# A change to a kernel

A Trainium2 kernel in raw Bass. Each change is traced through the code before it is run; then its result is given, and at the end why.

## The inputs

The reference program's inputs, by name, type and shape:

~~~text
L0_attn_h_t: float32 [8, 1024, 256]
L0_attn_W_DQ: float32 [256, 32]
L0_attn_b_DQ: float32 [32]
L0_attn_W_UQ: float32 [32, 1024]
L0_attn_b_UQ: float32 [1024]
L0_attn_W_DKV: float32 [256, 32]
L0_attn_b_DKV: float32 [32]
L0_attn_W_UK: float32 [32, 1024]
L0_attn_b_UK: float32 [1024]
L0_attn_W_UV: float32 [32, 1024]
L0_attn_b_UV: float32 [1024]
L0_attn_W_QR: float32 [32, 256]
L0_attn_b_QR: float32 [256]
L0_attn_W_KR: float32 [256, 32]
L0_attn_b_KR: float32 [32]
L0_attn_W_O: float32 [1024, 256]
L0_attn_b_O: float32 [256]
L0_ffn_g_info: float32 [12, 2, 256]
L0_ffn_W_qkv: float32 [256, 768]
L0_ffn_W_proj: float32 [256, 256]
L0_ffn_b_proj: float32 [256]
~~~

## The kernel

This version passes the check below. Parts that the changes do not touch are left out, as marked.

~~~python
import concourse.bass as bass
from concourse import mybir
from contextlib import ExitStack
F32 = mybir.dt.float32
F32R = mybir.dt.float32r
ALU = mybir.AluOpType
ACT = mybir.ActivationFunctionType
AX = mybir.AxisListType
B, S, D = 8, 1024, 256
HA, CA, DK = 8, 32, 128
HB, DB, REG = 16, 16, 5
P = 128
NC = S // P
HALF = S // 2
KD = D // P
QA_, QB_ = HA // 4, HB // 4
GA, GB = 2 * QA_, 2 * QB_
GROUPS = GA + GB
BIG = float(2.0 ** 60)
SCALE_A = float((DK + CA) ** -0.5)
SCALE_B = float(DB ** -0.5)
# ... lines 22 to 24 left out
A_MAX_ROWS = A_DIMS + 2
A_ROWS = A_MAX_ROWS + 2 * HA
B_DIMS = 3 * DB
B_MAX_ROWS = B_DIMS + 2
B_ROWS = B_MAX_ROWS + 2
STEPS_A, STEPS_B = GA * NC, GB * NC
STEPS = STEPS_A + STEPS_B
PARTS = 4
STORES = ("cq", "qk0", "kt0", "kb", "qk1", "kt1", "qk2", "qk3")
RING = 4
COS_PARTS = 8
# ... lines 36 to 42 stand in the diff
    return [("m" + kind, g, a, c, kh, e) for c in range(4) for a in range(2) for kh in range(2) for e in range(2)]
def heads_of(kind, g):
    return (g // 2, g % 2) if kind == "a" else (g % QB_, g // QB_)
# ... lines 46 to 66 left out
        at = s.index(("kt0", b, 0) if more else ("qk0", b, 0))
# ... lines 68 to 89 left out
def place(s, at, kind, nxt):
    units = max_units(kind, nxt)
    for i in range(NC):
# ... lines 93 to 100 left out
        elif len(s) == STEPS_B:
# ... lines 102 to 111 left out
def jobs_b(more):
    s = [[[] for _ in range(PARTS)] for _ in range(STEPS_B)]
    for g in range(GB):
        if g + 1 < GB:
# ... lines 116 to 121 stand in the diff
    for c in range(NC):
        s[RV_AT + c // 2][2].append(("rv", c))
    for c, at in enumerate((45, 47, 53, 55)):
        s[at][2].append(("po", c))
    for g in range(GB):
        if g + 2 < GB:
            place(s, g * NC, "b", g + 2)
        elif more:
            place(s, g * NC, "a", g + 2 - GB)
    return s
def jobs_a(first):
    s = [[[] for _ in range(PARTS)] for _ in range(STEPS_A)]
    for g in range(GA):
        if g + 1 == GA:
# ... lines 136 to 143 stand in the diff
            place(s, g * NC, "b", g + 2 - GA)
# ... lines 145 to 154 stand in the diff
    used, at, turn = list(used), {}, 0
    for j, of in jobs:
        bank = 2 if j[0] == "rv" else turn % of
        at[j] = bank, used[bank]
        used[bank] += 1
        turn = turn if j[0] == "rv" else bank + 1
# ... lines 161 to 179 stand in the diff
    def before(self):
        return self.fixed if self.b is None else self.b * LOOP[self.bank] + self.fixed
    def upto(self):
        return self.fixed + 1 if self.b is None else self.b * LOOP[self.bank] + (self.fixed + 1)
def pass_spot(job):
    return Spot(AT_PASS[job])
def a_spot(n, b, job):
# ... lines 187 to 192 stand in the diff
    def __init__(self, eng, sem):
        self.eng, self.sem, self.base, self.n = eng, sem, 0, 0
    def link(self, ins):
        self.n += 1
        ins.then_inc(self.sem, 1)
    def settle(self):
        self.eng.wait_ge(self.sem, self.base + self.n)
# ... lines 200 to 203 left out
def program(nc, ctx, io, out):
    def sb(name, shape, dt=F32):
        return ctx.enter_context(nc.sbuf_tensor(name, shape, dt))
    def pb(name, cols):
        return ctx.enter_context(nc.psum_tensor(name, [P, cols], F32))
    def sem(name):
        return ctx.enter_context(nc.semaphore(name))
    def dram(name, shape):
        return nc.dram_tensor(name, shape, F32, kind="Internal").ap()
    cq_d = dram("cq_d", [B, 2, CA, S])
    kb_d = dram("kb_d", [B, 2, HA, S])
    kt_d = dram("kt_d", [B, QA_, 2, P, S])
    qk_d = dram("qk_d", [B, QB_, 2, P, S])
    va_d = dram("va_d", [B, P, NC * CA])
# ... lines 218 to 224 stand in the diff
    mask_rows = mask_d.rearrange("s (w b c) i -> s w b (c i)", w=2, b=B)
    with nc.sbuf_tensor("early", [P, 12288], F32) as early_:
        early = early_[:, :]
    KB = sb("KB", [P, QB_ * 2, S], F32R)
    QB = sb("QB", [P, QB_ * 2, S], F32R)
    KA = sb("KA", [P, HA, S], F32R)
    QA = sb("QA", [P, S], F32R)
    PT = sb("PT", [P, 2, 4, HALF])
# ... lines 233 to 239 stand in the diff
    OS = sb("OS", [P, HALF])
    RB = sb("RB", [P, 2, HALF])
    with nc.sbuf_tensor("stg", [P, 2, S], F32) as stg_:
        stg = stg_
    PRT = sb("PRT", [P, NC, P])
    Z = sb("Z", [P, 2 * QB_ * 144], F32R)
    latT = sb("latT", [P, S])
    Wqkv = sb("Wqkv", [P, KD, 3 * D])
    Wlat = sb("Wlat", [P, KD, 96])
    Wp = sb("Wp", [P, PACK, D])
    halves = sb("halves", [P, 2])
    NA = sb("NA", [P, QA_, D])
    Gk = sb("Gk", [97, HA, CA])
    Gb = sb("Gb", [97, HA])
    cst = sb("cst", [P, D])
    ident = sb("ident", [P, P])
    ones32 = sb("ones32", [P, 32])
    bdkv = sb("bdkv", [P, CA])
    blat = sb("blat", [96, 1])
# ... lines 259 to 265 stand in the diff
    rt2 = sb("rt2", [P, 2, PACK, 8])
    rvs = sb("rvs", [P, PACK, 2, 8])
    def of_v(c, h):
# ... lines 269 to 272 left out
    SR = latT
# ... lines 274 to 290 left out
    wq_x = take(KD * (D + HB)).rearrange("p (k c) -> p k c", k=KD)
# ... lines 292 to 296 left out
    n2, dots, root, newton = [take(NH) for _ in range(4)]
    lnb = take(112)
    simT, small = take(B * NC), take(64)
    stats = lnb[:, 0:48].rearrange("p (c s) -> p c s", c=NC)
    mv = [lnb[:, 48 + 16 * i:64 + 16 * i].rearrange("p (c s) -> p c s", c=NC) for i in range(2)]
    rstd = [lnb[:, 80 + 8 * i:88 + 8 * i] for i in range(2)]
# ... lines 303 to 316 stand in the diff
    passed = sem("passed")
    w_in = sem("w_in")
# ... lines 319 to 347 left out
    m_full = [sem(f"m_full{i}") for i in range(4)]
    m_free = [sem(f"m_free{i}") for i in range(4)]
    s_full = sem("s_full")
    e_done = sem("e_done")
# ... lines 352 to 359 stand in the diff
    rc_in = sem("rc_in")
    rc_done = sem("rc_done")
    rec_out = sem("rec_out")
    rb_in = [sem(f"rb_in{i}") for i in range(2)]
    o_done = sem("o_done")
# ... lines 365 to 385 left out
    def wait_apart(eng, what, count):
        eng.wait_ge(what, count)
        eng.sem_inc(passed, 1)
# ... lines 389 to 398 left out
    def _(sp):
        def ld(dst, src):
            sp.dma_start(dst, src).then_inc(w_in, 16)
# ... lines 402 to 455 left out
        def load_b(n, q):
            for side, dst, parts in ((0, QB, PART_Q), (1, KB, PART_K)):
                for e in range(2):
                    for i, part in enumerate(parts):
                        src = qk_d[n, q, part, 64 * side:64 * side + 64].rearrange("(a e d) s -> e d a s", a=2, e=2)
                        rows = slice(64 * e + DB * i, 64 * e + DB * i + DB)
                        sp.dma_start(dst[rows, 2 * q:2 * q + 2].bitcast(F32), src[e]).then_inc(ld_b[q], 16)
                    src = mask_rows[1 - side, :, n, :].unsqueeze(1).to_broadcast([2, 2, S])
                    rows = slice(64 * e + B_DIMS, 64 * e + B_MAX_ROWS)
                    sp.dma_start(dst[rows, 2 * q:2 * q + 2].bitcast(F32), src).then_inc(ld_b[q], 16)
        def shift(n, kind, g, spot):
            at = n * GROUPS + (g if kind == "a" else GA + g)
            slot = g % 2
            q, hf = heads_of(kind, g)
            cols = slice(hf * HALF, (hf + 1) * HALF)
            wait_apart(sp, m_free[spot.bank], spot.upto())
            sp.dma_start(sh_d[slot].rearrange("w p i -> p w i"), sh[:, :, :]).then_inc(sh_out, 16)
            wait_apart(sp, sh_out, at * 16 + 16)
            if kind == "a":
                row = A_MAX_ROWS + 8 * q
                sp.dma_start(QA[row:row + 8, cols].bitcast(F32),
                             sh_d[slot].rearrange("w (h c) i -> (w h) (c i)", h=4)).then_inc(sha_in, 16)
            else:
                src = sh_d[slot].rearrange("w (e a c) i -> e w a (c i)", e=2, a=2)
                for e in range(2):
                    rows = slice(64 * e + B_MAX_ROWS, 64 * e + B_ROWS)
                    sp.dma_start(QB[rows, 2 * q:2 * q + 2, cols].bitcast(F32), src[e]).then_inc(shb_in, 16)
        def dens(n, kind, g):
            at = n * GROUPS + (g if kind == "a" else GA + g)
            slot = g % 2
# ... lines 486 to 505 stand in the diff
            if kind == "a":
                src = rec_d[slot].unsqueeze(1).to_broadcast([4, 32, HALF])
            else:
                src = recb_d[slot].rearrange("h w s -> (h w) s").unsqueeze(1).to_broadcast([8, 16, HALF])
            sp.dma_start(RB[:, slot, :], src).then_inc(rb_in[slot], 16)
        def load_residual(b, f):
            wait_apart(sp, out_done, PRIMED + b * 32 + f * 16)
            sp.dma_start(XR[:, :, :], io["x"][b, f * HALF:(f + 1) * HALF, :].rearrange("(c p) d -> p c d", p=P)
                         ).then_inc(xr_in, 16)
        def store_out(b, f, spots):
            for spot in spots:
                wait_apart(sp, m_free[spot.bank], spot.upto())
            sp.dma_start(out[b, f * HALF:(f + 1) * HALF, :].rearrange("(c p) d -> p c d", p=P), XR[:, :, :]
                         ).then_inc(out_done, 16)
        def freed(b, q):
            wait_apart(sp, e_done, b * (2 * STEPS) + 2 * (STEPS_A + NC * (QB_ + q + 1)))
        def load_z(b):
# ... lines 523 to 525 left out
            for e in range(2):
                lo = 64 * e
                dst = Zb[:, :, 8 * e:8 * e + 8].bitcast(F32)
                src = QB[:, :, 0:8].bitcast(F32)
                sp.dma_start(dst[lo:lo + B_DIMS], src[lo:lo + B_DIMS]).then_inc(z_in, 16)
                for w in range(2):
                    to, of = lo + B_DIMS + w, lo + B_DIMS + 1 - w
                    sp.dma_start(dst[to:to + 1], src[of:of + 1]).then_inc(z_in, 16)
        def passing(j):
# ... lines 535 to 553 left out
            elif kind in STORES and j[2] == 1:
                spot = pass_spot(j)
                wait_apart(sp, m_free[spot.bank], spot.upto())
                store(j[1], kind)
            elif kind == "va":
                b, spot = j[1], pass_spot(j)
                wait_apart(sp, m_free[spot.bank], spot.upto())
                sp.dma_start(va_d[b], VAs[:, b % 2, :]).then_inc(va_out[b % 2], 16)
            elif kind == "v" and j[2] == NC - 1:
                spot = pass_spot(j)
                wait_apart(sp, m_free[spot.bank], spot.upto())
# ... lines 565 to 572 left out
        def masks_out():
            for f in range(2):
                spot = pass_spot(("mt", f))
                wait_apart(sp, m_free[spot.bank], spot.upto())
# ... lines 577 to 580 left out
                sp.dma_start(KB[64 * e + B_MAX_ROWS:64 * e + 64, :, :].bitcast(F32),
                             ones_d.unsqueeze(1).to_broadcast([64 - B_MAX_ROWS, 2 * QB_, S])).then_inc(ones_in, 16)
# ... lines 583 to 590 stand in the diff
                    masks_out()
                    load_b(0, 0)
                    wait_apart(sp, vb_out, B * 16)
                    load_vb(0)
                kind, nxt = ("a", g + 1) if g + 1 < GA else ("b", 0)
                if before or kind == "b":
                    shift(n, kind, nxt, a_spot(n, b, ("fa", kind, nxt)))
                if g:
                    dens(n, "a", g - 1)
                elif before:
                    dens(b, "b", GB - 1)
                if before:
# ... lines 603 to 622 left out
        def b_steps(b, last):
            n = b + 1
            for g in range(GB):
# ... lines 626 to 631 left out
                else:
                    dens(b, "a", GA - 1)
                if g == 0:
                    load_residual(b, 0)
                if not last:
                    if g == 1:
                        wait_apart(sp, pv_done, b * STEPS + STEPS_A)
# ... lines 639 to 644 left out
                    if g > 4:
                        freed(b, g - 5)
# ... lines 647 to 654 stand in the diff
                    recs(b, "a", GA - 1)
        a_steps(0, None, False)
# ... lines 657 to 660 left out
        dens(B - 1, "b", GB - 1)
        recs(B - 1, "b", GB - 1)
        store_out(B - 1, 1, [tail_spot(("po", c)) for c in range(4, NC)])
        wait_apart(sp, out_done, PRIMED + B * 32)
    @block.gpsimd
    def _(pool):
# ... lines 667 to 686 left out
        def split_cq(b):
            for hf in range(2):
                spot = pass_spot(("lat", b, hf))
                wait_apart(pool, m_free[spot.bank], spot.upto())
# ... lines 691 to 697 left out
        for j in PASS:
# ... lines 699 to 701 left out
                split_cq(j[1])
            elif j == ("cos", B - 2, COS_PARTS - 1):
# ... lines 704 to 715 stand in the diff
            nc.gpsimd.tensor_tensor(part, part, cst[:, :].unsqueeze(1).to_broadcast([P, 4, D]), ALU.add
                                    ).then_inc(xr_ready, 1)
        def scale(n, kind, g):
            at = n * GROUPS + (g if kind == "a" else GA + g)
            slot = g % 2
            q, hf = heads_of(kind, g)
            cols = slice(hf * HALF, (hf + 1) * HALF)
            wait_apart(pool, rb_in[slot], n * (GROUPS * 8) + ((g if kind == "a" else GA + g) // 2 * 16 + 16))
            wait_apart(pool, o_free, at + 1)
            if kind == "b" and q % 2:
                part, dst = OS[:, :], OB[:, q // 2, cols]
                nc.gpsimd.tensor_tensor(part, part, RB[:, slot, :], ALU.mult).then_inc(scaled, 1)
                wait_apart(pool, scaled, n * 4 + (g // 2 + 1))
                wait_apart(pool, o_done, n * GROUPS + (GA + g))
                nc.gpsimd.tensor_tensor(dst, dst, part, ALU.add).then_inc(o_done, 1)
            else:
# ... lines 732 to 748 stand in the diff
            n = b + 1
            residual(b, 0)
            for g in range(GB):
                if g < 2:
# ... lines 753 to 764 stand in the diff
    def _(act):
        def passing(j):
            kind = j[0]
            if kind == "t":
                _, b, f = j
                act.wait_ge(t_done, 2 * b + f + 1)
                nc.scalar.activation(xnT[b % 2][:, :, f * HALF:(f + 1) * HALF],
                                     Sg[f][:, :].rearrange("p (k s) -> p k s", k=KD), ACT.Copy).then_inc(xt_ready, 1)
# ... lines 773 to 779 left out
            elif kind == "q":
                _, b, c = j
# ... lines 782 to 784 left out
                act.wait_ge(m_full[spot.bank], spot.upto())
                nc.scalar.activation(sq[c // 4][:, c % 4, :], M4[spot.bank][:, 0:D], ACT.Square)
                at = b * (NC * HB) + HB * c
                nc.scalar.activation(dots[:, at:at + HB], M4[spot.bank][:, D:D + HB], ACT.Copy
                                     ).then_inc(m_free[spot.bank], 1)
            elif kind in STORES and kind != "cq":
                _, b, hf = j
# ... lines 792 to 795 left out
                act.wait_ge(m_full[spot.bank], spot.upto())
                nc.scalar.activation(ring[buf][0:rows, 0, hf * HALF:(hf + 1) * HALF].bitcast(F32R),
                                     M4[spot.bank][0:rows, :], ACT.Copy).then_inc(hi_done, 1)
            elif kind == "v":
                _, b, c = j
# ... lines 801 to 805 left out
                act.wait_ge(m_full[spot.bank], spot.upto())
                nc.scalar.activation(values_of(c), M4[spot.bank][:, 0:D].rearrange("p (h w d) -> p h w d", w=2, h=HB // 2),
                                     ACT.Copy).then_inc(m_free[spot.bank], 1)
            elif kind == "va":
# ... lines 810 to 812 left out
                act.wait_ge(m_full[spot.bank], spot.upto())
                nc.scalar.activation(VAs[:, b % 2, :], M4[spot.bank][:, 0:D], ACT.Copy).then_inc(m_free[spot.bank], 1)
# ... lines 815 to 821 left out
        def exps(n, k, kind):
            step = n * STEPS + k
# ... lines 824 to 830 stand in the diff
                                     Sg[pair][:, :].rearrange("p (j s) -> p j s", j=2), ACT.Exp,
                                     scale=SCALE_A if kind == "a" else SCALE_B).then_inc(e_done, 1)
        def take_out(n, kind, g):
            at = GA + g if kind == "b" else g
            q, hf = heads_of(kind, g)
            cols = slice(hf * HALF, (hf + 1) * HALF)
            act.wait_ge(pv_done, n * STEPS + NC * (at + 1))
            if kind == "a":
                nc.scalar.activation(OA[:, q, cols], O[:, :], ACT.Copy).then_inc(o_free, 1)
            elif q % 2:
                if g > 1:
                    act.wait_ge(o_done, n * GROUPS + (at - 1))
# ... lines 843 to 853 stand in the diff
                if k == 0 and before:
# ... lines 855 to 862 stand in the diff
                if k == 0:
# ... lines 864 to 871 stand in the diff
                    nc.scalar.activation(SR[:, hf * HALF:(hf + 1) * HALF], M4[spot.bank][:, :], ACT.Copy
                                         ).then_inc(m_free[spot.bank], 1)
                if k == RT_AT - 2:
                    act.wait_ge(sr_ready, b + 1)
                    nc.scalar.activation(SR[:, :], SR[:, :], ACT.Exp, bias=rmx[:, 1:2], scale=SCALE_B
                                         ).then_inc(pr_ready, 1)
                if k in (RT_AT, RT_AT + 1):
                    hf, spot = k - RT_AT, b_spot(b, last, ("rt", k - RT_AT))
                    act.wait_ge(m_full[spot.bank], spot.upto())
                    nc.scalar.activation(PRT[:, 4 * hf:4 * hf + 4, :], M4[spot.bank][:, :].rearrange("p (c q) -> p c q", c=4),
                                         ACT.Copy).then_inc(m_free[spot.bank], 1)
# ... lines 883 to 889 left out
    def _(pe):
        mm = nc.tensor.matmul
        def passing(j):
            kind = j[0]
            if kind == "t":
                _, b, f = j
# ... lines 896 to 898 left out
                for k in range(KD):
                    for c in range(4):
                        done = nc.tensor.transpose(Sg[f][:, HALF * k + P * c:HALF * k + P * (c + 1)],
                                                   xn[:, b % 2, 4 * f + c, P * k:P * (k + 1)], ident[:, :])
                done.then_inc(t_done, 1)
# ... lines 904 to 910 left out
            if spot.fixed:
                pe.wait_ge(m_free[spot.bank], spot.before())
            m, b = M4[spot.bank], j[1]
            if kind in ("lat", "qk0", "qk1", "qk2", "qk3"):
# ... lines 915 to 922 left out
                for k in range(KD):
                    done = mm(m[0:rows, :], w[:, k, :], xnT[b % 2][:, k, hf * HALF:(hf + 1) * HALF],
                              start=(k == 0), stop=(k == KD - 1))
            elif kind in ("kt0", "kt1", "kb"):
                hf = j[2]
                lat = pass_spot(("lat", b, hf))
                pe.wait_ge(m_free[lat.bank], lat.upto())
                lhs = Gb[:, :] if kind == "kb" else Gk[:, 4 * int(kind[2]):4 * int(kind[2]) + 4, :].rearrange("p h i -> p (h i)")
                done = mm(m[0:store_rows(kind), :], lhs, latT[0:97, hf * HALF:(hf + 1) * HALF], start=True, stop=True)
            elif kind == "va":
                for c in range(NC):
                    done = nc.tensor.transpose(m[:, CA * c:CA * c + CA], latT[CA:2 * CA, c * P:(c + 1) * P],
                                               ident[CA:2 * CA, CA:2 * CA])
            elif kind == "q":
                for k in range(KD):
                    done = mm(m[:, 0:D + HB], xnT[b % 2][:, k, j[2] * P:(j[2] + 1) * P], wq_x[:, k, :],
                              start=(k == 0), stop=(k == KD - 1))
            elif kind == "v":
                for k in range(KD):
                    done = mm(m[:, 0:D], xnT[b % 2][:, k, j[2] * P:(j[2] + 1) * P], Wqkv[:, k, 2 * D:3 * D],
                              start=(k == 0), stop=(k == KD - 1))
            done.then_inc(m_full[spot.bank], 1)
        def job(j, spot, n, b, last_batch=False):
# ... lines 946 to 953 stand in the diff
            if kind in ("ma", "mb"):
                _, g, a, c, kh, e = j
                q, hf = heads_of(kind[1], g)
                at = (4 * hf + c) * P
                keys = slice(kh * HALF, (kh + 1) * HALF)
                fresh = a == 0 and c == 0 and kh == 0 and e == 0 and hf == 0
                if kind == "ma":
# ... lines 961 to 963 left out
                    done = mm(m[:, :], QA[0:A_MAX_ROWS, at:at + P], KA[0:A_MAX_ROWS, 4 * q + 2 * a + e, keys],
                              start=True, stop=True)
                else:
# ... lines 967 to 969 left out
                    done = mm(m[:, :], QB[rows, 2 * q + a, at:at + P], KB[rows, 2 * q + a, keys],
                              start=True, stop=True)
            elif kind == "fa":
                pe.wait_ge(nm_ready, n * GROUPS + ((j[2] if j[1] == "a" else GA + j[2]) + 1))
                done = nc.tensor.transpose(m[0:16, 0:P], nmx[:, :], ident[:, :])
            elif kind == "mt":
                if j[1] == 0:
                    pe.wait_ge(mask_ready, 1)
                done = nc.tensor.transpose(m[:, 0:P], masks[:, j[1], :, :].rearrange("p w c -> p (w c)"), ident[:, :])
            elif kind == "rs":
                if j[1] == 0:
                    pe.wait_ge(z_in, n * LD_Z + LD_Z)
                for i in range(2 * QB_):
                    done = mm(m[:, :], Z[:, 144 * i - 16 * i:144 * i - 16 * i + P],
                              KB[:, i, j[1] * HALF:(j[1] + 1) * HALF], start=(i == 0), stop=(i == 2 * QB_ - 1))
            elif kind == "rt":
                if j[1] == 0:
                    pe.wait_ge(pr_ready, n + 1)
                for c in range(4):
                    at = (4 * j[1] + c) * P
                    done = nc.tensor.transpose(m[:, c * P:(c + 1) * P], SR[:, at:at + P], ident[:, :])
            elif kind == "rv":
                c = j[1]
                rt = b_spot(n, last_batch, ("rt", c // 4))
                pe.wait_ge(m_free[rt.bank], rt.upto())
                for q in range(QB_):
                    for jj in range(4):
                        h = 4 * q + jj
                        done = mm(m[32 * jj:32 * jj + 32, 8 * q:8 * q + 8], of_v(c, h),
                                  PRT[:, c, 8 * h:8 * h + 8], start=(c == 0 and q == 0), stop=(c == NC - 1),
# ... lines 1000 to 1005 stand in the diff
                if j[1] == NC // 2:
                    pe.wait_ge(o_done, n * GROUPS + GROUPS)
                at = j[1] * P
                for q in range(QA_):
                    mm(m[:, 0:D], OA[:, q, at:at + P], NA[:, q, :], start=(q == 0), stop=False)
                for q in range(PACK):
                    done = mm(m[:, 0:D], OB[:, q, at:at + P], Wp[:, q, :], start=False, stop=(q == PACK - 1))
            done.then_inc(m_full[spot.bank], 1)
        def scores(n, k, kind, pair):
            g, c = k // NC, k % NC
            q, hf = heads_of(kind, g)
            qs, ks = slice(hf * HALF, (hf + 1) * HALF), slice(c * P, (c + 1) * P)
            step = k if kind == "a" else STEPS_A + k
            if c == 0 and pair == 0:
                if kind == "a":
                    pe.wait_ge(sha_in, max(GA, n * GA + (g + 1)) * 16)
                else:
                    pe.wait_ge(shb_in, n * (GB * 32) + (g + 1) * 32)
            if not (n == 0 and step == 0):
                pe.wait_ge(e_done, n * (2 * STEPS) + (2 * step + pair - 1))
            for e in ((0, 1) if kind == "a" or pair == 0 else (1, 0)):
                to = Sg[pair][:, e * HALF:(e + 1) * HALF]
# ... lines 1028 to 1033 left out
        def values(n, k, kind):
            g, c = k // NC, k % NC
            q, _ = heads_of(kind, g)
            step = k if kind == "a" else STEPS_A + k
            if c == 0 and not (n == 0 and step == 0):
                pe.wait_ge(o_free, n * GROUPS + step // NC)
            elif c == 0:
                pe.wait_ge(m_free[3], U_PASS[3])
            if step == 0:
                pe.wait_ge(ld_va, n * 16 + 16)
            elif step == STEPS_A:
                pe.wait_ge(ld_vb, n * 16 + 16)
            pe.wait_ge(e_done, n * (2 * STEPS) + (2 * step + 2))
            for jj in range(4):
                lhs = VA[:, c, :] if kind == "a" else of_v(c, 4 * q + jj)
# ... lines 1049 to 1070 stand in the diff
            passing(j)
        pe.wait_ge(w_in, N_W)
        pe.wait_ge(xt_ready, 1)
        for h in range(HA):
            g = Sg[0][0:97, 64 * h:64 * h + 33]
            mm(g, Lp[:, h, :], Rp[:, h, :], start=True, stop=False)
            last = mm(g, sel[0:CA, :], KRp[0:CA, h, :], start=False, stop=True)
        last.then_inc(setup_pe, 1)
        for h in range(HA):
            j, q = h % 4, h // 4
            last = mm(M[1 + q][32 * j:32 * j + 32, 0:D], Wuv[:, h, :], Wo[:, h, :], start=True, stop=True)
        last.then_inc(setup_pe, 1)
        pe.wait_ge(setup_dve, 1)
        for h in range(HA):
            last = mm(M[0][:, 0:D], buvb[:, h, :], Wo[:, h, :], start=(h == 0), stop=(h == HA - 1))
# ... lines 1086 to 1089 left out
        def a_steps(n, b, before):
            slots = JOBS_A if before else JOBS_A0
            def some(k, part):
                for j in slots[k][part]:
                    job(j, a_spot(n, b, j), b if j[0] == "po" else n, b)
            for k in range(STEPS_A):
# ... lines 1096 to 1098 left out
                scores(n, k, "a", 1)
                some(k, 2)
                if k:
# ... lines 1102 to 1109 stand in the diff
            slots = JOBS_LAST if last else JOBS_B
            def some(k, part):
                for j in slots[k][part]:
                    at = ("rv", 0) if j[0] == "rv" else j
                    job(j, b_spot(b, last, at), of_batch(j, n, b), b, last)
            for k in range(STEPS_B):
# ... lines 1116 to 1118 left out
                scores(b, k, "b", 1)
                some(k, 2)
                if k:
# ... lines 1122 to 1129 stand in the diff
            b_steps(b, False)
            a_steps(b + 1, b, True)
        b_steps(B - 1, True)
        values(B - 1, STEPS_B - 1, "b")
        for j in TAIL:
            job(j, tail_spot(j), B - 1, B - 1, True)
    @block.vector
    def _(dve):
        v = nc.vector
        own = Tally(dve, chain)
        def inverse(y, x, t, ready=None):
            for link in (lambda: v.reciprocal(y, y),
                         lambda: v.tensor_tensor(t, y, y, ALU.mult),
                         lambda: v.tensor_tensor(t, t, x, ALU.mult),
                         lambda: v.tensor_scalar(t, t, -0.5, 1.5, ALU.mult, ALU.add)):
                own.link(link())
                own.settle()
            last = v.tensor_tensor(y, y, t, ALU.mult)
# ... lines 1148 to 1152 left out
        def measure(b):
# ... lines 1154 to 1162 left out
            v.tensor_scalar(var, mv[b % 2][:, :, 1], EPS, None, ALU.add).then_inc(root_in, 1)
# ... lines 1164 to 1179 left out
        v.tensor_reduce(small[:, 16:32], g_sq.rearrange("p (h d) -> p h d", d=DB), AX.X, ALU.add).then_inc(root_in, 1)
# ... lines 1181 to 1195 left out
        v.tensor_tensor(bo, bo, bp, ALU.add).then_inc(setup_dve, 1)
# ... lines 1197 to 1205 left out
        v.tensor_tensor(cst[:, :], M[0][:, 0:D], bo, ALU.add).then_inc(setup_dve, 1)
# ... lines 1207 to 1259 left out
        def passing(j):
# ... lines 1261 to 1273 left out
            elif kind == "lat":
                _, b, hf = j
# ... lines 1276 to 1280 left out
                dve.wait_ge(m_full[spot.bank], spot.upto())
                v.tensor_scalar(latT[0:96, cols], M4[spot.bank][0:96, :], blat[:, 0:1], None, ALU.add
                                ).then_inc(m_free[spot.bank], 1)
            elif kind in STORES and kind != "cq":
                _, b, hf = j
# ... lines 1286 to 1289 left out
                cols = slice(hf * HALF, (hf + 1) * HALF)
                v.tensor_tensor(ring[buf][0:rows, 1, cols].bitcast(F32R), M4[spot.bank][0:rows, :],
                                ring[buf][0:rows, 0, cols], ALU.subtract).then_inc(m_free[spot.bank], 1)
            elif kind == "q" and j[2] % 4 == 3:
                _, b, c = j
                spot, at = pass_spot(j), b * (NC * HB) + 16 * (c - 3)
                dve.wait_ge(m_free[spot.bank], spot.upto())
                v.tensor_reduce(n2[:, at:at + 64], sq[c // 4].rearrange("p c (h d) -> p (c h) d", d=DB), AX.X, ALU.add
# ... lines 1298 to 1304 stand in the diff
            if kind in ("ma", "mb"):
                _, g, a, c, kh, e = j
                unit = 8 * a + 4 * e + c if kind == "ma" else 8 * e + 4 * a + c
                v.tensor_reduce(mx[:, g % 2, unit, kh:kh + 1], m[:, :], AX.X, ALU.max).then_inc(free, 1)
                if (a, c, kh, e) == (1, 3, 1, 1):
                    dve.wait_ge(free, spot.upto())
                    v.tensor_reduce(nmx[:, :], mx[:, g % 2], AX.X, ALU.max, negate=True).then_inc(nm_ready, 1)
            elif kind == "fa":
                at = j[2] if j[1] == "a" else GA + j[2]
                if not (n == 0 and at == 0):
                    dve.wait_ge(sh_out, n * (GROUPS * 16) + at * 16)
                own.link(v.tensor_copy(sh[:, 0, :].bitcast(F32R), m[0:16, 0:P]))
                own.settle()
# ... lines 1318 to 1320 left out
            elif kind == "rv":
                v.tensor_copy(rvs[:, :, :, :], m[:, 0:32].rearrange("p (q w r) -> p q w r", q=PACK, w=2)).then_inc(free, 1)
            elif kind == "po":
                c = j[1]
                if c % 4 == 0:
                    dve.wait_ge(xr_ready, n * 2 + (c // 4 + 1))
                v.tensor_tensor(XR[:, c % 4, :], m[:, 0:D], XR[:, c % 4, :], ALU.add).then_inc(free, 1)
# ... lines 1328 to 1334 stand in the diff
            own.link(v.tensor_reduce(rmx[:, 0:1], SR[:, :], AX.X, ALU.max))
            own.settle()
            v.tensor_scalar(rmx[:, 1:2], rmx[:, 0:1], -SCALE_B, None, ALU.mult).then_inc(sr_ready, 1)
        def registers(b, last, part):
            if part == 0:
                rv = b_spot(b, last, ("rv", 0))
                dve.wait_ge(m_free[rv.bank], rv.upto())
                for w in range(2):
                    own.link(v.stream_shuffle(rt1[:, :, w, :], rvs[:, :, w, :], [(1 - w) * DB + a % DB for a in range(32)]))
            elif part == 1:
                own.settle()
                own.link(v.reciprocal(rt1[:, :, :, :], rt1[:, :, :, :]))
            elif part == 2:
                own.settle()
                for w in range(2):
                    own.link(v.scalar_tensor_tensor(rt2[:, w], rvs[:, :, w, :], halves[:, w:w + 1], rt1[:, :, w, :],
                                                    ALU.mult, ALU.mult))
            else:
                own.settle()
                v.tensor_tensor(ORn[:, :, :], rt2[:, 0], rt2[:, 1], ALU.add).then_inc(or_ready, 1)
        def fix(b):
            wait_apart(dve, or_ready, b + 1)
            wait_apart(dve, o_done, b * GROUPS + (GA + QB_))
            v.scalar_tensor_tensor(OB[:, :, 0:REG], OB[:, :, 0:REG], 0.5, ORn[:, :, 0:REG], ALU.mult, ALU.add
# ... lines 1359 to 1361 left out
        def a_steps(n, b, before):
            slots = JOBS_A if before else JOBS_A0
# ... lines 1364 to 1374 stand in the diff
            for k in range(STEPS_B):
# ... lines 1376 to 1391 stand in the diff
            a_steps(b + 1, b, True)
            assert own.n == per, (own.n, per)
        own.base, own.n = (B - 1) * per + n0, 0
        b_steps(B - 1, True)
        invert(B - 1, "b", GB - 1)
        for j in TAIL:
            job(j, tail_spot(j), B - 1, B - 1)
def kernel(**inputs):
    import numpy as np
    import concourse.bacc as bacc
    from concourse.bass_utils import run_bass_kernel_spmd
    a = {k: np.ascontiguousarray(v) for k, v in inputs.items()}
    at = {k[len("L0_attn_"):]: v for k, v in a.items() if k.startswith("L0_attn_")}
# ... lines 1405 to 1423 left out
    arrays = {
# ... lines 1425 to 1433 left out
        "Wp": Wp, "halves": halves.reshape(P, 2),
        "bdkv": at["b_DKV"],
# ... lines 1436 to 1442 stand in the diff
    build(nc, io, out)
    r = run_bass_kernel_spmd(nc, [{f"in_{k}": v for k, v in arrays.items()}], core_ids=[0])
    return r.results[0]["out_0"]
~~~

## The check

Each version is built for the chip and then run in the instruction-level simulator with its race detector on. The run must end, and the outputs must be finite and agree with the reference within bounds. A version can fail by a data race, a semaphore race, a deadlock, NaN or inf, wrong values, a read of memory that it has not written, or a refusal by the build. The simulator fills memory that was never written with NaN and refuses most reads of bytes that still belong to an earlier tile.

## Change 1, to the kernel above

~~~diff
--- before.py
+++ after.py
@@ -36,7 +36,7 @@
 SILENT = ("x", "t", "ln", "root", "inv", "cq", "first", "cosroot", "cos", "draw")
 PRIMED = 1
 RS_AT, RT_AT, RV_AT, RX_AT = 3, 9, 12, 17
-PAIRS = STEPS_A // 2
+QUADS = STEPS_A // 4
 PACK = QB_ // 2
 ROOT_OPS = 5
 def max_units(kind, g):
@@ -116,6 +116,7 @@
             s[g * NC + 1][2].append(("fa", "b", g + 1))
         elif more:
             s[g * NC + 1][2].append(("fa", "a", 0))
+    s[3][3].append(("dn", QUADS - 1))
     for hf in range(2):
         s[RS_AT + hf][2].append(("rs", hf))
         s[RT_AT + hf][2].append(("rt", hf))
@@ -136,8 +137,10 @@
             s[g * NC + 1][2].append(("fa", "b", 0))
         elif not first:
             s[g * NC + 1][2].append(("fa", "a", g + 1))
+    for i in range(QUADS - 1):
+        s[4 * i + 7][3].append(("dn", i))
     if not first:
-        for c, at in enumerate((12, 13, 14, 15)):
+        for c, at in enumerate((13, 14, 15, 16)):
             s[at][2].append(("po", 4 + c))
     for g in range(GA):
         if g + 2 >= GA:
@@ -145,10 +148,10 @@
         elif not first:
             place(s, g * NC, "a", g + 2)
     return s
-def banks(slots, three):
+def banks(slots):
     out = []
     for k, step in enumerate(slots):
-        of = 3 if three is not None and k >= three and not RV_AT <= k < RV_AT + NC // 2 else 2
+        of = 2 if len(slots) == STEPS_B and RV_AT <= k < RV_AT + NC // 2 else 3
         out += [(j, of) for part in step for j in part if j[0] != "rv" or j[1] == 0]
     return out
 def index(jobs, used=(0, 0, 0, 0)):
@@ -161,19 +164,18 @@
     return at, tuple(used)
 def less(a, b):
     return tuple(x - y for x, y in zip(a, b))
-THREE = 3
 TAIL = [("po", c) for c in range(4, NC)]
 PASS = pass_jobs()
 AT_PASS, U_PASS = index([(j, 4) for j in PASS if j[0] not in SILENT])
 JOBS_A0, JOBS_A = jobs_a(True), jobs_a(False)
 JOBS_B, JOBS_LAST = jobs_b(True), jobs_b(False)
-AT_A0, R0 = index(banks(JOBS_A0, None), U_PASS)
-AT_B, U_B = index(banks(JOBS_B, THREE), R0)
-AT_A, U_A = index(banks(JOBS_A, None), U_B)
+AT_A0, R0 = index(banks(JOBS_A0), U_PASS)
+AT_B, U_B = index(banks(JOBS_B), R0)
+AT_A, U_A = index(banks(JOBS_A), U_B)
 LOOP = less(U_A, R0)
 R1 = tuple(x + (B - 1) * y for x, y in zip(R0, LOOP))
-AT_LAST, U_LAST = index(banks(JOBS_LAST, THREE), R1)
-AT_TAIL, _ = index([(j, 2) for j in TAIL], U_LAST)
+AT_LAST, U_LAST = index(banks(JOBS_LAST), R1)
+AT_TAIL, _ = index([(j, 3) for j in TAIL], U_LAST)
 class Spot:
     def __init__(self, at, b=None):
         (self.bank, self.fixed), self.b = at, b
@@ -187,6 +189,10 @@
     return Spot(AT_A0[job]) if b is None else Spot(AT_A[job], b)
 def b_spot(b, last, job):
     return Spot(AT_LAST[job]) if last else Spot(AT_B[job], b)
+def dn_spot(n, i):
+    if i + 1 < QUADS:
+        return a_spot(n, n - 1 if n else None, ("dn", i))
+    return b_spot(n, n + 1 == B, ("dn", i))
 def tail_spot(job):
     return Spot(AT_TAIL[job])
 class Tally:
@@ -218,7 +224,7 @@
     vb_d = dram("vb_d", [B, P, NC * (HB // 2) * 3 * DB])
     ones_d = dram("ones_d", [64 - B_MAX_ROWS, S])
     sh_d = dram("sh_d", [2, 2, 16, P])
-    den_d = dram("den_d", [2, 4, HALF])
+    den_d = dram("den_d", [2, 2, 4, HALF])
     rec_d = dram("rec_d", [2, 4, HALF])
     recb_d = dram("recb_d", [2, 4, 2, HALF])
     mask_d = dram("mask_d", [2, P, P])
@@ -233,7 +239,8 @@
     PTx = sb("PTx", [P, 2, 4, HALF])
     VB = sb("VB", [P, NC, HB // 2, 3 * DB])
     VA = sb("VA", [P, NC, CA])
-    SUM = sb("SUM", [P, 4, HALF])
+    SUM = sb("SUM", [P, 2, 4, HALF])
+    DEN = sb("DEN", [P, 2, HALF])
     XR = sb("XR", [P, NC // 2, D])
     OA = sb("OA", [P, QA_, S])
     OB = sb("OB", [P, PACK, S])
@@ -259,7 +266,7 @@
     mx = sb("mx", [P, 2, 16, 2])
     nmx = sb("nmx", [P, 16])
     sh = sb("sh", [16, 2, P])
-    RC = sb("RC", [P, 2, 16])
+    RC = sb("RC", [P, 2, 2, 16])
     rmx = sb("rmx", [P, 2])
     ORn = sb("ORn", [P, PACK, 8])
     rt1 = sb("rt1", [P, PACK, 2, 8])
@@ -303,14 +310,13 @@
     var, tiny = lnb[:, 96:104], lnb[:, 104:112]
     xin, xn = [t[:, :, :, :].rearrange("p i j c -> p (i j c)").rearrange("p (b c d) -> p b c d", b=2, c=NC)
                for t in (PT, PTx)]
-    xnT = [SUM[:, :, :].rearrange("p j c -> p (j c)").rearrange("p (k s) -> p k s", k=KD), OA[:, :, :]]
+    xnT = [SUM[:, 0].rearrange("p j c -> p (j c)").rearrange("p (k s) -> p k s", k=KD), OA[:, :, :]]
     sq = [XR[:, :, :], RB[:, :, :].rearrange("p w c -> p (w c)").rearrange("p (c d) -> p c d", c=4)]
     ring = [OB[:, :, :], QB[:, 4:6, :].bitcast(F32), QB[:, 6:8, :].bitcast(F32), stg[:, :, :]]
     VAs = OS[:, :].rearrange("p (w c) -> p w c", w=2)
     Sg = [pb(f"S{i}", 2 * HALF) for i in range(2)]
     O = pb("O", HALF)
     M = [pb(f"M{i}", HALF) for i in range(3)]
-    DN = M[2]
     M4 = [M[0], M[1], M[2], O]
     def probs(k):
         return (PT if k % 4 < 2 else PTx)[:, k % 2]
@@ -352,8 +358,6 @@
     pv_done = sem("pv_done")
     o_free = sem("o_free")
     summed = sem("summed")
-    dn_done = sem("dn_done")
-    dn_free = sem("dn_free")
     scaled = sem("scaled")
     zeros_in = sem("zeros_in")
     den_out = sem("den_out")
@@ -486,20 +490,26 @@
             q, hf = heads_of(kind, g)
             cols = slice(hf * HALF, (hf + 1) * HALF)
             if kind == "a":
-                wait_apart(sp, dn_free, n * GA + (g + 1))
-                src = RB[0:P:32, slot, :]
+                for i in (2 * g, 2 * g + 1):
+                    spot = dn_spot(n, i)
+                    wait_apart(sp, m_free[spot.bank], spot.upto())
+                sp.dma_start(den_d[slot].rearrange("w h s -> h w s"), DEN[0:P:32, :, :]).then_inc(den_out, 16)
+                wait_apart(sp, den_out, at * 16 + 16)
+                sp.dma_start(RC[:, slot, :, :], den_d[slot].rearrange("w h (r c) -> (h r) w c", c=16)
+                             ).then_inc(rc_in, 16)
             else:
                 wait_apart(sp, o_free, at + 1)
                 src = OS[0:P:32, :] if q % 2 else OB[DB:P:32, q // 2, cols]
-            sp.dma_start(den_d[slot], src).then_inc(den_out, 16)
-            wait_apart(sp, den_out, at * 16 + 16)
-            sp.dma_start(RC[:, slot, :], den_d[slot].rearrange("h (r c) -> (h r) c", c=16)).then_inc(rc_in, 16)
+                sp.dma_start(den_d[slot, 0], src).then_inc(den_out, 16)
+                wait_apart(sp, den_out, at * 16 + 16)
+                sp.dma_start(RC[:, slot, 0, :], den_d[slot, 0].rearrange("h (r c) -> (h r) c", c=16)
+                             ).then_inc(rc_in, 16)
         def recs(n, kind, g):
             at = n * GROUPS + (g if kind == "a" else GA + g)
             slot = g % 2
             wait_apart(sp, rc_done, at + 1)
             to = rec_d[slot] if kind == "a" else recb_d[slot, :, slot, :]
-            sp.dma_start(to.rearrange("h (r c) -> h r c", c=16), RC[:, slot, :]).then_inc(rec_out, 16)
+            sp.dma_start(to.rearrange("h (r c) -> h r c", c=16), RC[:, slot, 0, :]).then_inc(rec_out, 16)
             wait_apart(sp, rec_out, at * 16 + 16)
             if at >= 2:
                 wait_apart(sp, o_done, at - 1)
@@ -583,8 +593,6 @@
             wait_apart(sp, ones_in, 32)
         def a_steps(n, b, before):
             for g in range(GA):
-                if before and g == 0:
-                    load_residual(b, 1)
                 if not before and g == 0:
                     for i in range(2):
                         wait_apart(sp, va_out[i], B // 2 * 16)
@@ -647,8 +655,7 @@
                         load_b(n, g - 5)
                 if g == 7:
                     store_out(b, 0, [b_spot(b, last, ("po", c)) for c in range(4)])
-                    if last:
-                        load_residual(b, 1)
+                    load_residual(b, 1)
                 if g:
                     recs(b, "b", g - 1)
                 else:
@@ -704,12 +711,17 @@
                 pool.wait_ge(ext_ready, 1)
                 nc.gpsimd.partition_all_reduce(small[:, 8:10], small[:, 0:2], P, bass.bass_isa.ReduceOp.max
                                                ).then_inc(ext_all, 1)
-        def add_pair(n, i):
-            k = 2 * i + 1
-            if n or i:
-                wait_apart(pool, dn_done, n * PAIRS + i)
+        def add_four(n, i, t):
+            k, done = 4 * i + t, n * (3 * QUADS) + 3 * i
+            four = SUM[:, i % 2]
+            if t == 1:
+                if n or i >= 2:
+                    spot = dn_spot(n, i - 2) if i >= 2 else dn_spot(n - 1, QUADS - 2 + i)
+                    wait_apart(pool, m_full[spot.bank], spot.upto())
+            else:
+                wait_apart(pool, summed, done + t - 1)
             wait_apart(pool, e_done, n * (2 * STEPS) + (2 * k + 2))
-            nc.gpsimd.tensor_tensor(SUM[:, :, :], probs(k - 1), probs(k), ALU.add).then_inc(summed, 1)
+            nc.gpsimd.tensor_tensor(four, probs(k - 1) if t == 1 else four, probs(k), ALU.add).then_inc(summed, 1)
         def residual(b, f):
             part = XR[:, :, :]
             wait_apart(pool, xr_in, b * 32 + f * 16 + 16)
@@ -732,17 +744,16 @@
                 dst = OA[:, q, cols] if kind == "a" else OB[:, q // 2, cols]
                 nc.gpsimd.tensor_tensor(dst, dst, RB[:, slot, :], ALU.mult).then_inc(o_done, 1)
         def a_steps(n, b, before):
-            for i in range(PAIRS):
-                g, at = i // 4, i % 4
-                add_pair(n, i)
-                if at == 0:
-                    if g >= 2:
-                        scale(n, "a", g - 2)
+            for i in range(QUADS):
+                add_four(n, i, 1)
+                if i % 2 == 0:
+                    if i >= 4:
+                        scale(n, "a", i // 2 - 2)
                     elif before:
-                        scale(b, "b", GB - 2 + g)
-                if before and i == 1:
-                    residual(b, 1)
-                if not before and i == 6:
+                        scale(b, "b", GB - 2 + i // 2)
+                add_four(n, i, 2)
+                add_four(n, i, 3)
+                if not before and i == 3:
                     pool.wait_ge(st_out[3], NUSE * B * 16)
                     nc.gpsimd.memset(Z[:, :].bitcast(F32), 0.0).then_inc(z_clear, 1)
         def b_steps(b, last):
@@ -753,12 +764,12 @@
                     scale(b, "a", GA - 2 + g)
                 else:
                     scale(b, "b", g - 2)
+            residual(b, 1)
         a_steps(0, None, False)
         for b in range(B - 1):
             b_steps(b, False)
             a_steps(b + 1, b, True)
         b_steps(B - 1, True)
-        residual(B - 1, 1)
         scale(B - 1, "b", GB - 2)
         scale(B - 1, "b", GB - 1)
     @block.scalar
@@ -824,7 +835,8 @@
             if step >= 4:
                 act.wait_ge(pv_done, step - 3)
                 if 4 <= k < STEPS_A + 4:
-                    act.wait_ge(summed, n * PAIRS + ((k - 4) // 2 + 1))
+                    j = k - 4
+                    act.wait_ge(summed, n * (3 * QUADS) + (3 * (j // 4) + max(0, j % 4 - 1) + 1))
             for pair in range(2):
                 act.wait_ge(s_full, n * (2 * STEPS) + (2 * k + pair + 1))
                 nc.scalar.activation(probs(k)[:, 2 * pair:2 * pair + 2, :],
@@ -843,11 +855,13 @@
                 nc.scalar.activation(OS[:, :], O[:, :], ACT.Copy).then_inc(o_free, 1)
             else:
                 nc.scalar.activation(OB[:, q // 2, cols], O[:, :], ACT.Copy).then_inc(o_free, 1)
-        def take_dens(n, g):
-            act.wait_ge(dn_done, n * PAIRS + 4 * (g + 1))
-            if not (n == 0 and g < 2):
-                act.wait_ge(o_done, n * GROUPS + (g - 1))
-            nc.scalar.activation(RB[:, g % 2, :], DN[:, :], ACT.Copy).then_inc(dn_free, 1)
+        def take_dens(n, i):
+            spot, at = dn_spot(n, i), n * GROUPS + i // 2
+            if i % 2 == 0 and (n or i):
+                last = at - 1 if i else (n - 1) * GROUPS + (GA - 1)
+                act.wait_ge(den_out, last * 16 + 16)
+            act.wait_ge(m_full[spot.bank], spot.upto())
+            nc.scalar.activation(DEN[:, i % 2, :], M4[spot.bank][:, :], ACT.Copy).then_inc(m_free[spot.bank], 1)
         def a_steps(n, b, before):
             for k in range(STEPS_A):
                 exps(n, k, "a")
@@ -855,8 +869,8 @@
                     take_out(b, "b", GB - 1)
                 if k and k % NC == 0:
                     take_out(n, "a", k // NC - 1)
-                if k > NC and k % NC == 1:
-                    take_dens(n, k // NC - 1)
+                if k >= 8 and k % 4 == 0:
+                    take_dens(n, k // 4 - 2)
         def b_steps(b, last):
             for k in range(STEPS_B):
                 exps(b, STEPS_A + k, "b")
@@ -864,8 +878,8 @@
                     take_out(b, "a", GA - 1)
                 elif k % NC == 0:
                     take_out(b, "b", k // NC - 1)
-                if k == 1:
-                    take_dens(b, GA - 1)
+                if k in (0, 4):
+                    take_dens(b, QUADS - 2 + k // 4)
                 if k in (RS_AT, RS_AT + 1):
                     hf, spot = k - RS_AT, b_spot(b, last, ("rs", k - RS_AT))
                     act.wait_ge(m_full[spot.bank], spot.upto())
@@ -946,8 +960,6 @@
             kind = j[0]
             if kind == "rv" and j[1]:
                 pass
-            elif spot.bank == 2 and spot.fixed in (R0[2], R1[2]):
-                pe.wait_ge(dn_free, b * GA + GA)
             elif not (spot.b is None and spot.fixed == 0):
                 pe.wait_ge(m_free[spot.bank], spot.before())
             m = M4[spot.bank]
@@ -1000,6 +1012,12 @@
                                   skip_group_check=True)
                 if c + 1 < NC:
                     return
+            elif kind == "dn":
+                i = j[1]
+                pe.wait_ge(summed, n * (3 * QUADS) + (3 * i + 3))
+                for jj in range(4):
+                    done = mm(m[32 * jj:32 * jj + 32, :], ones32[:, :], SUM[:, i % 2, jj, :], start=True, stop=True,
+                              skip_group_check=True)
             elif kind == "po":
                 if j[1] == 0:
                     pe.wait_ge(reg_fix, n + 1)
@@ -1049,22 +1067,8 @@
                 last = mm(O[32 * jj:32 * jj + 32, :], lhs, probs(step)[:, jj, :], start=(c == 0), stop=(c == NC - 1),
                           skip_group_check=True)
             last.then_inc(pv_done, 1)
-        def denominators(n, b, i):
-            g, c = i // 4, i % 4
-            if c == 0:
-                if g == 0 and b is not None:
-                    pe.wait_ge(m_free[2], b * LOOP[2] + U_B[2])
-                elif g == 0:
-                    pe.wait_ge(m_free[2], U_PASS[2])
-                else:
-                    pe.wait_ge(dn_free, n * GA + g)
-            pe.wait_ge(summed, n * PAIRS + (i + 1))
-            for jj in range(4):
-                last = mm(DN[32 * jj:32 * jj + 32, :], ones32[:, :], SUM[:, jj, :],
-                          start=(c == 0), stop=(c == 3), skip_group_check=True)
-            last.then_inc(dn_done, 1)
         def of_batch(j, n, b):
-            own = j[0] in ("mb", "rs", "rt", "rv", "po") or (j[0] == "fa" and j[1] == "b")
+            own = j[0] in ("mb", "dn", "rs", "rt", "rv", "po") or (j[0] == "fa" and j[1] == "b")
             return b if own else n
         pe.wait_ge(const_ready, 1)
         for j in PASS[:2]:
@@ -1102,8 +1106,6 @@
                     values(n, k - 1, "a")
                 elif before:
                     values(b, STEPS_B - 1, "b")
-                if k >= 3 and k % 2 == 1:
-                    denominators(n, b, (k - 3) // 2)
                 some(k, 3)
         def b_steps(b, last):
             n = b + 1
@@ -1122,8 +1124,6 @@
                     values(b, k - 1, "b")
                 else:
                     values(b, STEPS_A - 1, "a")
-                if k == 1:
-                    denominators(b, b, PAIRS - 1)
                 some(k, 3)
         a_steps(0, None, False)
         for b in range(B - 1):
@@ -1298,7 +1298,7 @@
                                 ).then_inc(sim_done, 1)
         def job(j, spot, n, b):
             kind = j[0]
-            if kind in ("rs", "rt") or (kind == "rv" and j[1] + 1 < NC):
+            if kind in ("dn", "rs", "rt") or (kind == "rv" and j[1] + 1 < NC):
                 return
             full, free, m = m_full[spot.bank], m_free[spot.bank], M4[spot.bank]
             dve.wait_ge(full, spot.upto())
@@ -1328,7 +1328,11 @@
         def invert(n, kind, g):
             at = n * GROUPS + (g if kind == "a" else GA + g)
             wait_apart(dve, rc_in, at * 16 + 16)
-            v.reciprocal(RC[:, g % 2, :], RC[:, g % 2, :]).then_inc(rc_done, 1)
+            of = RC[:, g % 2, 0, :]
+            if kind == "a":
+                own.link(v.tensor_tensor(of, of, RC[:, g % 2, 1, :], ALU.add))
+                own.settle()
+            v.reciprocal(of, of).then_inc(rc_done, 1)
         def peak(b, last):
             rs = b_spot(b, last, ("rs", 1))
             dve.wait_ge(m_free[rs.bank], rs.upto())
@@ -1364,11 +1368,10 @@
             for k in range(STEPS_A):
                 for j in (j for part in slots[k] for j in part):
                     job(j, a_spot(n, b, j), b if j[0] == "po" else n, b)
-                if k % NC == 5:
-                    if k >= NC:
-                        invert(n, "a", k // NC - 1)
-                    elif before:
-                        invert(b, "b", GB - 1)
+                if k == 5 and before:
+                    invert(b, "b", GB - 1)
+                if k >= 15 and k % NC == 7:
+                    invert(n, "a", k // NC - 1)
         def b_steps(b, last):
             n = b + 1
             slots = JOBS_LAST if last else JOBS_B
@@ -1376,16 +1379,18 @@
                 if k == 44:
                     fix(b)
                 for j in (j for part in slots[k] for j in part):
-                    own_batch = j[0] in ("mb", "rs", "rt", "rv", "po") or (j[0] == "fa" and j[1] == "b")
+                    own_batch = j[0] in ("mb", "dn", "rs", "rt", "rv", "po") or (j[0] == "fa" and j[1] == "b")
                     job(j, b_spot(b, last, ("rv", 0) if j[0] == "rv" else j), b if own_batch else n, b)
                 if k == RS_AT + 3:
                     peak(b, last)
                 if 0 <= k - RX_AT < 4:
                     registers(b, last, k - RX_AT)
-                if k % NC == 5:
-                    invert(b, *(("b", k // NC - 1) if k >= NC else ("a", GA - 1)))
+                if k == 7:
+                    invert(b, "a", GA - 1)
+                if k >= NC and k % NC == 5:
+                    invert(b, "b", k // NC - 1)
         a_steps(0, None, False)
-        n0, per = own.n, GROUPS + 1 + 5
+        n0, per = own.n, GROUPS + 1 + 5 + GA
         for b in range(B - 1):
             own.base, own.n = b * per + n0, 0
             b_steps(b, False)
@@ -1436,7 +1441,7 @@
         "blat": np.concatenate([at["b_DQ"], at["b_DKV"], at["b_KR"]])[:, None],
     }
     arrays = {k: np.ascontiguousarray(v) for k, v in arrays.items()}
-    nc = bacc.Bacc("TRN2", target_bir_lowering=False, num_devices=1)
+    nc = bacc.Bacc("TRN2", target_bir_lowering=False, num_devices=1, dynamic_dma_scratch_size=1024)
     io = {k: nc.dram_tensor(f"in_{k}", v.shape, mybir.dt.from_np(v.dtype), kind="ExternalInput").ap()
           for k, v in arrays.items()}
     out = nc.dram_tensor("out_0", (B, S, D), F32, kind="ExternalOutput").ap()
~~~

### Trace

1. The hunks in order:
 - `PAIRS` becomes `QUADS` = 32 // 4 = 8.
 - `jobs_b` gains ("dn", 7) at step 3, part 3. `jobs_a` gains dn i at 4i+7, part 3, for i = 0..6, and po moves to steps 13..16.
 - `banks` gives three banks everywhere except B steps 12..15. The tail uses three, and `dn_spot` is new.
 - `den_d`, `SUM` and `RC` gain a dimension, `DEN` is new, and `xnT[0]` becomes `SUM[:, 0]`.
 - `DN`, `dn_done` and `dn_free` go.
 - SP: `dens`, `recs`, and `load_residual(b, 1)` moves to g == 7.
 - Pool: `add_four`, and `residual(b, 1)` moves to the end of B.
 - ScalarE: the `summed` count and `take_dens`.
 - TensorE: the dn job replaces `denominators`.
 - VectorE: `invert` adds two halves, its steps move, and `per` grows by `GA`.
 - The builder's DMA scratch becomes 1024.

2. Space, in bytes per partition. KB, QB, KA and QA make 102400. PT and PTx bring 135168, VB and VA 148480, SUM 164864, DEN 168960, XR 173056, OA and OB 189440, OS 191488, RB 195584, PRT 199680, Z 204288, latT 208384, Wqkv 214528, Wlat 215296. Wp, halves and NA bring 219400, Gk and Gb 220456, cst, ident, ones32, bdkv and blat 222252. mx, nmx, sh and RC bring 223852, and rmx, ORn, rt1, rt2 and rvs 224308. The Trainium skill's SBUF page gives 224 KiB active less the descriptor scratch. With 1024 of scratch that is about 228,200, leaving about 3,900. The old total was 211892 against about 212,800, so unseen buffers take at most about 900. It fits. All printed data DMAs issue from SP, whose descriptors do not use that ring.

3. Pool sums. For quad i, t=1 reads probs 4i and 4i+1. t=2 waits `summed` at 24n+3i+1, and t=3 waits 24n+3i+2, so the read-modify-write on `four` is ordered by a semaphore even across Q7 cores. Each operand has its `e_done` wait of 2k+2. All operands are SBUF.

4. Can ScalarE overwrite a probability tile too early? With j = k-4, j=0 and j=1 need count 1, j=2 needs 2, j=3 needs 3, and j=31 needs 24. These match the adds that read each tile. `pv_done` covers TensorE. The count is exact.

5. Is SUM reused before TensorE reads it? `add_four(n, 2, 1)` waits for `m_full` of dn 0. For n=1, i=0 maps to dn 6 and i=1 to dn 7 of batch 0. dn 7 is `b_spot(n, n+1 == B, ...)`, the same spot `job` receives, and `of_batch` returns b for it. dn i waits `summed` at 24n+3i+3, after its third add. At n=0 the first add waits for an exp fed by scores issued after the pass, so the `xnT[0]` reads are over.

6. PSUM. A dn job writes four 32-partition quadrants of one bank, each with `start=True`, and nothing accumulates across quads. The deleted `dn_free` wait is replaced by the general `m_free[spot.bank]` at `spot.before()`. ScalarE increments `m_free` once and VectorE returns early for dn, so the count per use stays one. The `rv` accumulation keeps bank 2: B steps 12..15 use only 0 and 1, and step 16 onward waits for rv's own free. Bank 3 gets no jobs after the pass.

7. DEN reuse. `take_dens` for even i waits `den_out` for the last a-group: n=0, i=2 gives 16, and n=1, i=0 gives (0+3)*16+16 = 64. Odd i follows on the same engine. SP waits for both frees before reading DEN. The halves land as den_d [w, h, s]; "(h r) w c" has r step 16, count 32, and h step 512, giving [128, 2, 16]. A whole group's sum is DEN 0 plus DEN 1, which `invert` forms.

8. `invert` chain: the add is linked and settled before the reciprocal. Counts: a_steps gives 3 (k = 15, 23, 31) and b_steps gives 1 (k = 7). That is 4 = GA, which the `assert own.n == per` needs, and n0 already holds the first three.

9. SP order. For g=1 in A, dens 0 waits for dn 0 and 1, taken by ScalarE at steps 8 and 12. `invert` at 15 follows. Group 3 waits for dn 6 and 7, taken at B steps 0 and 4, and its invert is at B step 7. No wait points backwards there.

10. Residual. `load_residual(b, 1)` at B g=7 follows `store_out(b, 0)`, whose last po is at step 55, and waits `out_done` 1+32b+16. Pool adds at the end of B, before the next po at A step 13. po 4 needs all twelve `o_done`. `scale(b, "b", 7)` runs after the add needing exp 9, so it can arrive. SP lines 603 to 622, with the second store, are left out.

11. Can the shared banks lock? dn i is issued at step 4i+7 part 3, and ScalarE frees it only after `exps` of step 4i+8, which needs `scores(n, k, "a", 1)` of that step. Jobs between the two are the rest of part 3 and those issued before that scores call. With three banks, two such jobs are harmless, while a third would need dn's bank and close a cycle. `max_units` gives 32 units over 8 steps, four per step, and their division among parts is in `place` lines 93 to 111, left out. A division of one per part would give three. One with two or more in part 2 gives at most two. The printed lines do not settle it.

12. B step 3 has the same shape, with the take at B step 4. The rs jobs are in part 2, after both scores, and ScalarE can free them in the same step, so they add nothing to the cycle.

13. Weighing: data order, counts, space, shapes and accumulation all close. The riskiest new access is Pool's overwrite of `SUM[:, i % 2]`, closed by `wait_apart(pool, m_full[spot.bank], spot.upto())`. The one open danger is a deadlock through `take_dens` arriving a step after dn, which depends on unseen placement. On the printed lines the forecast is a pass, with deadlock the main alternative.

Verdict before the run: it passes the check (chance of passing: 57 in 100).

### Result

The version deadlocked.

~~~text
DeadlockException: Deadlock detected!
simulate(): machine quiescent with 10 timeline(s) still parked — deadlock:
  Core 0: PE waits for ACT, ACT waits for PE.
  Core 0: PE is stuck at I-12214 (EventSemaphore, just before kernel.py:982): m_free1 (Sem141) is 111 and must be >= 112. ACT I-6126 (Activation, kernel.py:864) would add 1, but comes 2 instructions after I-6123, where ACT is stuck; 1079 more instructions would add to it.
  Core 0: ACT is stuck at I-6123 (Activation, kernel.py:851): pv_done (Sem146) is 23 and must be >= 24. PE I-12222 (Matmult, kernel.py:1067) would add 1, but comes 6 instructions after I-12214, where PE is stuck; 744 more instructions would add to it.
  Core 0: PL is stuck at I-3716 (EventSemaphore, just before kernel.py:724): e_done (Sem145) is 50 and must be >= 52. ACT I-6130 (Activation, kernel.py:842) would add 1, but comes 4 instructions after I-6123, where ACT is stuck; 1485 more instructions would add to it.
  Core 0: DVE is stuck at I-29833 (TensorReduce, kernel.py:1308): m_full1 (Sem137) is 112 and must be >= 113. PE I-12215 (Matmult, kernel.py:982) would add 1, but comes 1 instruction after I-12214, where PE is stuck; 1078 more instructions would a
~~~

## Trying a fix

PE waits for `m_free1` 112 (it is 111), which the ACT copy in `take_dens` would supply. ACT waits for `pv_done` 24 (it is 23), which PE's `values` would supply. The DVE line, cut at its end, only waits for PE's blocked job. Count 24 is `take_out(0, "a", 2)` at k = 24, and needs `values` of step 23, which PE issues in step 24 after `some(k, 2)`. dn 4, issued at step 23, holds bank 1; a later job needs it before `values`, likely in part 2. ACT's `take_dens(0, 4)` follows `take_out`, closing the circle. The added lines `if k >= 8 and k % 4 == 0:` set it off. A repair must free dn's bank before waiting for `values`; reordering ACT keeps three banks. `b_steps` has the same slip at k = 0.

~~~diff
--- before.py
+++ after.py
@@ -868,17 +868,17 @@
                 if k == 0 and before:
                     take_out(b, "b", GB - 1)
+                if k >= 8 and k % 4 == 0:
+                    take_dens(n, k // 4 - 2)
                 if k and k % NC == 0:
                     take_out(n, "a", k // NC - 1)
-                if k >= 8 and k % 4 == 0:
-                    take_dens(n, k // 4 - 2)
         def b_steps(b, last):
             for k in range(STEPS_B):
                 exps(b, STEPS_A + k, "b")
+                if k in (0, 4):
+                    take_dens(b, QUADS - 2 + k // 4)
                 if k == 0:
                     take_out(b, "a", GA - 1)
                 elif k % NC == 0:
                     take_out(b, "b", k // NC - 1)
-                if k in (0, 4):
-                    take_dens(b, QUADS - 2 + k // 4)
                 if k in (RS_AT, RS_AT + 1):
                     hf, spot = k - RS_AT, b_spot(b, last, ("rs", k - RS_AT))
~~~

After `exps` of a step, `take_dens` needs only the dn job PE issued one step earlier and, for even i, `den_out` of the preceding a-group, which needs no `take_out` of the same step. So ACT frees the bank while PE waits, and `values` follows. No count or space changes. The remaining risk is a job placed before `scores(n, k, "a", 1)`, or its B counterpart, that needs dn's bank, or a later fault in the left-out SP lines. A pass is likelier. Chance of passing: 77 in 100.

The patched version deadlocked.

~~~text
DeadlockException: Deadlock detected!
simulate(): machine quiescent with 12 timeline(s) still parked — deadlock:
  Core 0: PE waits for ACT, ACT waits for PE.
  Core 0: PE is stuck at I-12381 (EventSemaphore, just before kernel.py:982): m_free0 (Sem140) is 123 and must be >= 124. ACT I-6179 (Activation, kernel.py:864) would add 1, but comes 2 instructions after I-6176, where ACT is stuck; 1068 more instructions would add to it.
  Core 0: ACT is stuck at I-6176 (Activation, kernel.py:842): s_full (Sem144) is 65 and must be >= 66. PE I-12385 (Matmult, kernel.py:1050) would add 1, but comes 3 instructions after I-12381, where PE is stuck; 1470 more instructions would add to it.
  Core 0: PL is stuck at I-3749 (EventSemaphore, just before kernel.py:728): xr_in (Sem176) is 0 and must be >= 16. SP I-590 (DMACopy, kernel.py:523) would add 16, but comes 11 instructions after I-574,
~~~

### A second try, on top of the first

The first circle, through `pv_done`, is gone, but the patch fell short: `take_dens` still came after `exps`. Now ACT waits for `s_full` 66 (it is 65). That is 2k + pair + 1 with n = 0, k = 32, pair 1: B step 0. PE would supply it, but stands before an earlier matmul, waiting for `m_free0` 124 (it is 123). `take_dens` supplies that, for dn 6 of A step 31, and follows those `exps`. This is the shape step 11 feared, at B step 0; likely one more job precedes the second scores there. Pool's `xr_in` wait follows from it; that line is cut. A repair must take dn before `exps` of the step, in both loops, needing only exponentials already done.

~~~diff
--- before.py
+++ after.py
@@ -865,16 +865,16 @@
         def a_steps(n, b, before):
             for k in range(STEPS_A):
+                if k >= 8 and k % 4 == 0:
+                    take_dens(n, k // 4 - 2)
                 exps(n, k, "a")
                 if k == 0 and before:
                     take_out(b, "b", GB - 1)
-                if k >= 8 and k % 4 == 0:
-                    take_dens(n, k // 4 - 2)
                 if k and k % NC == 0:
                     take_out(n, "a", k // NC - 1)
         def b_steps(b, last):
             for k in range(STEPS_B):
-                exps(b, STEPS_A + k, "b")
                 if k in (0, 4):
                     take_dens(b, QUADS - 2 + k // 4)
+                exps(b, STEPS_A + k, "b")
                 if k == 0:
                     take_out(b, "a", GA - 1)
~~~

dn i is issued at step 4i+7 after `values` of step 4i+6, and its sums need `e_done` only through step 4i+3. So ACT can take it before `exps` of step 4i+8, whatever PE places next, and no circle through ACT's scores or values waits remains. The earlier `den_out` wait concerns a group whose quads were taken four steps before. Counts and space stand. Left-out SP stores in later batches remain unproved, and a race could still appear there. Chance of passing: 80 in 100.

The patched version passed the check.

The pass confirms that taking dn before the step's `exps` breaks the circle at B step 0, as the first patch had broken the one in A; the patched version was not run on a chip. It cures the fault and keeps three banks, but ACT now waits for dn before it starts the step's `exps`. "must take dn before `exps` of the step, in both loops" overstates, and so does the first try's "must free dn's bank before waiting for `values`": a bank that the other jobs do not take would also break the circles, as in the code before the change. Only B step 0 was shown to need dn before `exps`, and the A hunk was not tested alone. The messages place the blocked jobs: with `e_done` at 50 both scores of step 24 were out, so the first stands in part 2; with `s_full` at 65 the second stands between the two scores of B step 0. Of the group behind the `den_out` wait only the later quad was taken four steps before; the earlier was taken eight steps before, and for i = 0 of a later batch both were taken in the preceding B loop.

## Why change 1 failed

The deciding rule is that ACT and PE each meet their waits in the order in which the code issues them, so a bank that ACT frees stays taken until every wait ahead of that copy is met. No TensorE job that needs the bank may precede an instruction those waits need.

Before the change, dn had bank 2 to itself through the A steps and the first three B steps, where the jobs rotated over banks 0 and 1. In those steps no rotating job waited for a bank that `take_dens` frees.

The two runs showed two such waits. In A the one inside `take_out` reaches past part 2 of the step; at B step 0 the one inside `exps` reaches the second scores. The patched order leaves ahead of the copy only waits that need nothing issued after dn. A chip would hang too: the Trainium skill's hang page names unsatisfiable semaphore waits as a cause.

The trace in hindsight. Step 11 asked the right question but counted only to the scores call. At k = 8, 16 and 24, `take_out` stood between `exps` and `take_dens` and needed `values(n, k - 1)`, so part 2 counts as well. That makes "two or more in part 2 gives at most two" too weak a test. The order inside ScalarE's `a_steps` and TensorE's `some(k, 2)` before `values` were both printed.

The scores cycle that step 11 feared was real too. It appeared at B step 0, after the first patch had broken the circle in A. Step 12 tested only dn 7 and missed dn 6, issued at A step 31 and taken at B step 0. The two stops fell on different sides of the second scores, so one split of units could not be assumed for every step.

To carry over. When a job joins a rotation of shared buffers, such as PSUM banks, list every wait ahead of the instruction that frees its buffer in the consumer's stream, and count the jobs that take buffers of the rotation up to the latest producer instruction those waits need. Do this separately for steps where an extra group-end wait applies, and where one loop hands over to the next.
